# A change to a kernel

A Trainium2 kernel in raw Bass. Each change is traced through the code before it is run; then its result is given, and at the end why.

## The kernel

This version passes the check below. Parts that the changes do not touch are left out, as marked.

~~~python
import concourse.bass as bass
from concourse import mybir
from contextlib import ExitStack
def xattn_moe_kernel(nc, x, ctx, mask, Ws, W, w, b, Wcw, bcw, Wcb, bcb, gate_w, gate_b, w1, b1, w2, b2, out):
    fp32 = mybir.dt.float32
    i32 = mybir.dt.int32
    u32 = mybir.dt.uint32
    f32r = mybir.dt.float32r
    ALU = mybir.AluOpType
    ACT = mybir.ActivationFunctionType
    X = mybir.AxisListType.X
    ds = bass.ds
    P = 128
    B, S, D = x.shape
    T = ctx.shape[1]
    E, _, FF = w1.shape
    DC = D // P
    NI = S // P
    NF = FF // P
    TOK = B * S
    CAP = -(-5 * TOK // (4 * E))
    NS = CAP // P
    assert NS * P == CAP and NF % 8 == 0 and B % 2 == 0
    G = 4
    NG = -(-T // G)
    TP = NG * G
    HB_ = B // 2
    EPS = 1e-5
    NEG = 1e30
    BIG = 1.0e6
    MAGIC = 1597463007.0
    PAY = D + 4
    QF = 2
# ... lines 34 to 39 left out
    with st:
        def sb(name, shape, dt=fp32):
            return st.enter_context(nc.sbuf_tensor(name, shape, dt))
        def sem(name):
            return st.enter_context(nc.semaphore(name))
        def phase():
            return st.enter_context(ExitStack())
        def part(stack, name, shape, dt=fp32):
# ... lines 48 to 55 stand in the diff
        ones = sb("ones", [P, P])
        onesel = sb("onesel", [P, G, G])
        wsel = sb("wsel", [P, G, G])
        w_col = sb("w_col", [P, DC])
        b_col = sb("b_col", [P, DC])
# ... lines 61 to 67 stand in the diff
        active = sb("active", [T, B])
        kpos = sb("kpos", [T, 4, B])
# ... lines 70 to 73 left out
        counts = sb("counts", [1, 4, B])
        ctl = sb("ctl", [1, 2, B], i32)
# ... lines 76 to 86 stand in the diff
        ws_in = sb("ws_in", [P, 2, NI])
# ... lines 88 to 93 stand in the diff
        top = sb("top", [P, 2, NI])
        psum_e = sb("psum_e", [P, NI])
        run = sb("run", [P, NI + 1, E])
        cume = sb("cume", [P, 2, NI, E])
        pos = sb("pos", [P, 4, NI])
        out_idx = sb("out_idx", [P, NS], u32)
        load_n = sb("load_n", [1, 3, E])
# ... lines 101 to 117 stand in the diff
        perm = part(prelude, "perm", [T, B, T])
        wc_wide = part(prelude, "wc_wide", [P, 2, DC, P])
# ... lines 120 to 137 stand in the diff
        b2wide = part(experts, "b2wide", [P, 2, D])
        relu_out = part(experts, "relu_out", [P, QF, CAP])
# ... lines 140 to 143 left out
        w2h = [part(experts, f"w2h{k}", [P, QF, D], f32r) for k in (0, 1)]
        w2l = [part(experts, f"w2l{k}", [P, QF, D], f32r) for k in (0, 1)]
# ... lines 146 to 152 stand in the diff
        bankY = PS[:, 0:NS, :]
# ... lines 154 to 169 stand in the diff
        s_xn = sem("xn_ready")
        s_afull = sem("bankA_filled")
        s_afree = sem("bankA_read")
# ... lines 173 to 179 left out
        s_zs = sem("scores_shifted")
        s_exp = sem("exp_done")
# ... lines 182 to 189 stand in the diff
        s_cnt = sem("expert_counts_ready")
        s_slot = sem("slots_ready")
        s_store = [sem(f"x2_stored_{k}") for k in (0, 1)]
# ... lines 193 to 213 left out
        s_dn = sem("unit_added_to_output")
        s_u = sem("residual_rows_ready")
# ... lines 216 to 230 stand in the diff
            engine.wait_ge(semaphore, value)
# ... lines 232 to 262 stand in the diff
                sp.dma_start(b2wide[:, ds(e % 2, 1), :].rearrange("p k d -> p (k d)"),
                             b2[ds(e, 1), :].broadcast_to([P, D])).then_inc(s_b2, 16)
# ... lines 265 to 270 stand in the diff
                    sp.wait_ge(s_w1l, j + 1)
                    load_w1(e_to, i_to, k)
                    if rows:
                        sp.wait_ge(s_yr, e * NS + 1)
                        load_rows(e + 1)
                    sp.wait_ge(s_w2l, j + 1)
# ... lines 277 to 288 left out
            for k in (0, 1):
                sp.wait_ge(s_store[k], HB_ * 16 + 16)
            sp.wait_ge(s_yo, E * NS * 16)
            sp.wait_ge(s_blank, 16)
        @block.gpsimd
        def _(pool):
            pool.memset(ones[:, :], 1.0).then_inc(s_const, 1)
            pool.memset(ident[:, :], 0.0).then_inc(s_const, 1)
            pool.memset(blank[:, :], 0.0).then_inc(s_const, 1)
            pool.memset(onesel[:, :, :], 0.0).then_inc(s_const, 1)
            pool.memset(txtT[:, :, :, T:TP], 0.0).then_inc(s_const, 1)
# ... lines 300 to 315 left out
            pool.affine_select(out=ident[:, :], in_=ident[:, :], compare_op=ALU.not_equal, fill=1.0,
                               base=0, pattern=[[-1, P]], channel_multiplier=1).then_inc(s_const, 1)
            pool.affine_select(out=triu[:, :], in_=ones[:, :], compare_op=ALU.is_ge, fill=0.0,
                               base=0, pattern=[[1, P]], channel_multiplier=-1).then_inc(s_const, 1)
            pool.affine_select(out=onesel[:, :, :], in_=onesel[:, :, :], compare_op=ALU.not_equal, fill=1.0,
                               base=0, pattern=[[1, G], [-1, G]], channel_multiplier=0).then_inc(s_const, 1)
            pool.memset(blank[:, PAY - 1:PAY], BIG).then_inc(s_const, 1)
            pool.wait_ge(s_const, 17)
            pool.dma_start(buf.rearrange("(s p) d -> p s d", p=P),
                           blank[:, None, :].broadcast_to([P, E * NS, PAY])).then_inc(s_blank, 16)
            pool.sem_inc(s_payfree, 2)
            for k in (0, 1):
                pool.sem_inc(s_store[k], 16)
            pool.sem_inc(s_yfree, 1)
            pool.wait_ge(s_blank, 16)
            def batch(bb, k):
                wait_apart(pool, s_slot, bb + 1)
                for i in range(NI):
                    pool.indirect_dma_start(buf, bass.IndirectOffsetOnAxis(ap=slot_idx[k][:, i:i + 1], axis=0),
                                            pay[k][:, i, :], None, bounds_check=E * CAP - 1,
                                            oob_is_err=False).then_inc(s_scat, 16)
                pool.wait_ge(s_scat, (bb + 1) * NI * 16)
                pool.sem_inc(s_payfree, 1)
# ... lines 339 to 341 left out
            for k in (0, 1):
                pool.wait_ge(s_store[k], HB_ * 16 + 16)
# ... lines 344 to 352 left out
        def _(act):
            act.dma_start(gw_rows[:, :], gate_w).then_inc(s_ldw, 16)
            act.dma_start(b1rows[:, :], b1.rearrange("e (f p) -> (e f) p", p=P)).then_inc(s_ldw, 16)
            act.dma_start(w_col[:, :], w.rearrange("(c p) o -> p (c o)", p=P),
                          allow_slow_non_contiguous=True).then_inc(s_ldw, 16)
            act.dma_start(b_col[:, :], b.rearrange("o (c p) -> p (o c)", p=P),
                          allow_slow_non_contiguous=True).then_inc(s_ldw, 16)
            act.dma_start(wc_col[:, 0, :], Wcw.rearrange("o (c p) -> p (o c)", p=P),
                          allow_slow_non_contiguous=True).then_inc(s_ldw, 16)
            act.dma_start(wc_col[:, 1, :], Wcb.rearrange("o (c p) -> p (o c)", p=P),
                          allow_slow_non_contiguous=True).then_inc(s_ldw, 16)
            act.dma_start(bc_col[:, 0:1], bcw.rearrange("(a o) -> a o", a=1).broadcast_to([P, 1])).then_inc(s_ldw, 16)
            act.dma_start(bc_col[:, 1:2], bcb.rearrange("(a o) -> a o", a=1).broadcast_to([P, 1])).then_inc(s_ldw, 16)
            act.dma_start(gb_row[:, :], gate_b.rearrange("(a o) -> a o", a=1).broadcast_to([P, E])).then_inc(s_ldw, 16)
            f = 0
            def filled():
# ... lines 369 to 442 stand in the diff
                act.wait_ge(s_up, HP * j + HP)
                act.activation(w1h[k][:, :, :], w1s[k][:, :, :], ACT.Copy).then_inc(s_w1h, 1)
            def w2_high(j, k, n):
                act.wait_ge(s_w2[k], (n + 1) * 16)
                act.wait_ge(s_dn, j + 1)
                act.activation(w2h[k][:, :, :], w2s[k][:, :, :], ACT.Copy).then_inc(s_w2h, 1)
            def hidden(j):
                for m in range(HP):
                    act.wait_ge(s_hl, HP * j + m + 1)
                    wait_apart(act, s_up, HP * (j + 2) + m + 1)
                    for f in ([m] if m < QF else range(QF)):
                        src, cols = (bankH[f], slice(0, WIDE)) if m < QF else                             (bankH4[:, f * P:(f + 1) * P], slice(WIDE, CAP))
                        ins = act.activation(relu_out[:, f, cols], src, ACT.Relu, bias=b1T[:, ds(j * QF + f, 1)])
                    ins.then_inc(s_hf, 1)
            def x_high(fill, e, s, bank):
                act.wait_ge(s_xf, fill + 1)
                act.activation(xh[:, ds(e % 2, 1), :, ds(s * P, P)].rearrange("p k c n -> p (k c) n"),
                               bankH[bank].rearrange("p (c n) -> p c n", c=DC), ACT.Copy).then_inc(s_xh, 1)
# ... lines 461 to 505 left out
        def _(dve):
            def wait(engine, semaphore, value):
                engine.wait_ge(semaphore, value)
            class Chain:
                def __init__(self, semaphore, base):
                    self.semaphore, self.base, self.n = semaphore, base, 0
                def link(self, ins, apart=False):
                    self.n += 1
                    ins.then_inc(self.semaphore, 1)
                    (wait_apart if apart else wait)(dve, self.semaphore, self.base + self.n)
# ... lines 516 to 518 left out
            dve.sem_inc(s_up, 2 * HP)
            dve.sem_inc(s_hf, HP)
# ... lines 521 to 527 stand in the diff
            dve.wait_ge(s_preA2, 1)
            cnt_cum, cnt_all = bankT[0:T, 0:B], bankT[:, B:2 * B]
# ... lines 530 to 550 left out
            dve.nop().then_inc(s_ctl, 1)
            pre.link(dve.memset(bankT, 0.0))
            dve.wait_ge(s_ldw, 9 * 16)
            for m in (0, 1):
# ... lines 555 to 592 stand in the diff
                with dve.Fori(0, n) as g:
                    kk = k0 + g
                    for t in range(G):
                        dve.wait_ge(s_h, kk * G + t + 1)
                        dve.wait_ge(s_hfree, kk * G + t + 3)
                        chain = Chain(s_gch, kk * 2 * G + 2 * t)
# ... lines 599 to 602 left out
                        dve.scalar_tensor_tensor(part, h_ring[:, t, 3, :], w_col[:, 3:4], part,
                                                 ALU.mult, ALU.add).then_inc(s_sum, 1)
                    dve.wait_ge(s_hfree, kk * G + G + G)
                    dve.wait_ge(s_row, kk + 1)
# ... lines 607 to 614 stand in the diff
                    return r[:, ds(bb, 1), :].broadcast_to([P, NI, T])
                ep.link(dve.tensor_tensor(z[:, :, :], rT, key_row(bias_row), ALU.add))
# ... lines 617 to 622 stand in the diff
                ep.link(dve.tensor_tensor(pw[:, 1, :, :], prob[:, :, :], key_row(cb_row), ALU.mult))
                dve.reciprocal(rden[:, :], nd[:, 0, :])
# ... lines 625 to 657 stand in the diff
                ep.link(dve.tensor_tensor(eq[:, :, :], lg[:, :, :], top_wide, ALU.is_equal))
                ep.link(dve.tensor_tensor(eq[:, :, :], eq[:, :, :], erev[:, None, :].broadcast_to([P, NI, E]), ALU.mult))
# ... lines 660 to 671 stand in the diff
                ep.link(dve.tensor_tensor(cume[:, 0, :, :], cnt, run[:, 0:NI, :], ALU.add))
                ep.link(dve.tensor_tensor(cume[:, 0, :, :], cume[:, 0, :, :], onehot[:, :, :], ALU.mult))
                ep.link(dve.tensor_tensor(cume[:, 1, :, :], onehot[:, :, :],
                                          ebase[:, None, :].broadcast_to([P, NI, E]), ALU.mult))
                ep.link(dve.tensor_reduce(pos[:, 0:2, :], cume[:, :, :, :], X, ALU.add))
# ... lines 677 to 691 stand in the diff
                                       tile_edge[:, :, :], ALU.is_gt))
            fin.link(dve.tensor_reduce(load_n[:, 1, :], past_tile[:, :, :], X, ALU.add))
# ... lines 694 to 706 left out
            def hidden(j, k):
                for m in range(HP):
                    part_of = (slice(None), m, slice(0, WIDE)) if m < QF else (slice(None), slice(None), slice(WIDE, CAP))
                    src, high, low = relu_out[part_of], hh[k][part_of], hl[k][part_of]
                    dve.wait_ge(s_dn, j + 1)
                    dve.wait_ge(s_hf, HP * (j + 1) + m + 1)
                    dve.tensor_copy(high, src).then_inc(s_hh, 1)
                    dve.wait_ge(s_hh, HP * j + m + 1)
                    dve.tensor_tensor(low, src, high.bitcast(fp32), ALU.subtract).then_inc(s_hl, 1)
            def x_rows(fill, e, s, b):
# ... lines 717 to 721 left out
                dve.tensor_scalar(hx[b][:, :], tile(0, D), tile(D, D + 1), tile(D + 1, D + 2),
                                  ALU.subtract, ALU.mult).then_inc(s_hx, 1)
            def x_low(fill, e, s, bank):
                dve.wait_ge(s_xh, fill + 1)
                cols = [q[:, ds(e % 2, 1), :, ds(s * P, P)].rearrange("p k c n -> p (k c) n") for q in (xh, xl)]
                dve.tensor_tensor(cols[1], bankH[bank].rearrange("p (c n) -> p c n", c=DC), cols[0].bitcast(fp32),
                                  ALU.subtract).then_inc(s_xl, 1)
# ... lines 729 to 737 left out
            def finish(e):
# ... lines 739 to 741 left out
                for s in range(NS):
                    dve.scalar_tensor_tensor(y_out[:, s, :], bankY[:, s, :], rows[:, s, D + 2:D + 3], y_out[:, s, :],
                                             ALU.mult, ALU.add).then_inc(s_yr, 1)
# ... lines 745 to 783 left out
        def _(pe):
            pe.wait_ge(s_const, 17)
# ... lines 786 to 792 stand in the diff
                nonlocal f
# ... lines 794 to 800 stand in the diff
                    ins = pe.matmul(bk[:, c * T:(c + 1) * T], ctx_sb[:, n, c * P:(c + 1) * P], perm[:, n, :],
                                    start=True, stop=True)
                ins.then_inc(s_preA, 1)
            for hf in (0, 1):
                bk = bank()
# ... lines 806 to 808 left out
                ins.then_inc(s_preA, 1)
# ... lines 810 to 812 left out
            pe.wait_ge(s_preF, B)
            for m in (0, 1):
                for hf in (0, 1):
                    bk = bank()
                    for c in range(DC):
# ... lines 818 to 823 stand in the diff
                    for c in range(DC):
                        ins = pe.matmul(bk[:, 0:HB_ * T], Ws_sb[:, c, c2 * P:(c2 + 1) * P], keys(c, hf),
# ... lines 826 to 859 stand in the diff
                k0 = pe.value_load(ctl[0:1, 1, ds(bb, 1)], min_val=0, max_val=B * NG)
                with pe.Fori(0, n) as g:
                    kk = k0 + g
                    pe.wait_ge(s_rfree, kk + 1)
                    bk = bankR[:, ds(kk % 2, 1), :].rearrange("p a f -> p (a f)")
                    for t in range(G):
                        wait_apart(pe, s_h, kk * G + t + 1)
                        pe.matmul(bk, wsel[:, t, :], h_ring[:, t, 0, :], start=(t == 0), stop=False)
                        wait_apart(pe, s_sum, kk * G + t + 1)
                        pe.matmul(bk, onesel[:, t, :], partial[:, t % 2, :], start=False,
                                  stop=(t == G - 1)).then_inc(s_hfree, 1)
                    wait_apart(pe, s_rfree, kk + 3)
                    for i in range(NI):
# ... lines 873 to 904 stand in the diff
                    emit(NW - 1)
# ... lines 906 to 958 left out
            def expert(e, last):
                n = pe.value_load(tiles_ctl[0:1, ds(e, 1)], min_val=1, max_val=NS)
                base = (e + 1) * len(FILLS)
# ... lines 962 to 1003 left out
~~~

## The check

Each version is built for the chip and then run in the instruction-level simulator with its race detector on. The run must end, and the outputs must be finite and agree with the reference within bounds. A version can fail by a data race, a semaphore race, a deadlock, NaN or inf, wrong values, a read of memory that it has not written, or a refusal by the build. The simulator fills memory that was never written with NaN and refuses most reads of bytes that still belong to an earlier tile.

## Change 1, to the kernel above

~~~diff
--- before.py
+++ after.py
@@ -48,8 +48,6 @@
             return stack.enter_context(nc.sbuf_tensor(name, shape, dt))[(slice(None),) * len(shape)]
         b1T = sb("b1T", [P, E * NF])
         tiles_ctl = sb("tiles_ctl", [1, E], i32)
-        w1s = [sb(f"w1s{k}", [P, DC, QF * P]) for k in (0, 1)]
-        w2s = [sb(f"w2s{k}", [P, QF, D]) for k in (0, 1)]
         slot_idx = [sb(f"slot_idx{k}", [P, NI], u32) for k in (0, 1)]
         ident = sb("ident", [P, P])
         triu = sb("triu", [P, P])
@@ -61,7 +59,6 @@
         wc_col = sb("wc_col", [P, 2, DC])
         bc_col = sb("bc_col", [P, 2])
         gwT = sb("gwT", [P, DC, E])
-        gw_rows = sb("gw_rows", [E, D])
         gb_row = sb("gb_row", [P, E])
         mask_i = sb("mask_i", [T, B], i32)
         maskf = sb("maskf", [T, B])
@@ -76,11 +73,16 @@
         erev = sb("erev", [P, E])
         ebase = sb("ebase", [P, E])
         tokid = sb("tokid", [P, NI])
-        ln_st = sb("ln_st", [P, NI, 6])
-        ln_mv = sb("ln_mv", [P, NI, 2])
-        ln_v = sb("ln_v", [P, NI])
-        ln_y = sb("ln_y", [P, NI], i32)
-        ln_t = sb("ln_t", [P, 2, NI])
+        ln_st = sb("ln_st", [P, B, NI, 6])
+        ln_mv = sb("ln_mv", [P, B, NI, 2])
+        mean_x = sb("mean_x", [P, B, NI])
+        var_x = sb("var_x", [P, B, NI])
+        rstd_x = sb("rstd_x", [P, B, NI], i32)
+        std_x = sb("std_x", [P, B, NI])
+        rsq_v = sb("rsq_v", [P, B, NI])
+        rsq_t = sb("rsq_t", [P, 2, B, NI])
+        rstd_2 = sb("rstd_2", [P, 1, NI], i32)
+        affine = sb("affine", [P, 6, NI])
         mx = sb("mx", [P, NI])
         nd = sb("nd", [P, 3, NI])
         rden = sb("rden", [P, NI])
@@ -88,6 +90,8 @@
         ws = sb("ws", [P, 2, NI])
         lg = sb("lg", [P, NI, E])
         lgd = sb("lgd", [P, NI, E])
+        lraw = [sb(f"lraw{k}", [P, 3, NI, E]) for k in (0, 1)]
+        counts_in = sb("counts_in", [P, 3, NI, E])
         lge = sb("lge", [P, NI, E])
         eq = sb("eq", [P, NI, E])
         onehot = sb("onehot", [P, NI, E])
@@ -101,17 +105,6 @@
         tile_edge = sb("tile_edge", [1, E, NS - 1])
         past_tile = sb("past_tile", [1, E, NS - 1])
         attention = phase()
-        x_sb = [part(attention, f"x_sb{k}", [P, NI, D]) for k in (0, 1)]
-        xn = [part(attention, f"xn{k}", [P, NI, D]) for k in (0, 1)]
-        W_sb = part(attention, "W_sb", [P, DC, D])
-        xnT = part(attention, "xnT", [P, DC, S])
-        featT = part(attention, "featT", [P, DC, S])
-        txtT = part(attention, "txtT", [P, DC, B, TP])
-        bias_row = part(attention, "bias_row", [P, B, T])
-        cw_row = part(attention, "cw_row", [P, B, T])
-        cb_row = part(attention, "cb_row", [P, B, T])
-        pay = [part(attention, f"pay{k}", [P, NI, PAY]) for k in (0, 1)]
-        blank = part(attention, "blank", [P, PAY])
         prelude = phase()
         Ws_sb = part(prelude, "Ws_sb", [P, DC, D])
         ctx_sb = part(prelude, "ctx_sb", [T, B, D])
@@ -120,18 +113,30 @@
         ctxT = part(prelude, "ctxT", [P, DC, B, T])
         maskw = part(prelude, "maskw", [T, B, P])
         b1rows = part(prelude, "b1rows", [E * NF, P])
+        gw_rows = part(prelude, "gw_rows", [E, D])
         prelude.close()
         h_ring = part(attention, "h_ring", [P, G, DC, S])
         partial = part(attention, "partial", [P, 2, S])
         rho_rows = part(attention, "rho_rows", [G, S])
-        h2 = part(attention, "h2", [P, NI, D])
-        h2T = part(attention, "h2T", [P, DC, S])
         z = part(attention, "z", [P, NI, T])
         zs = part(attention, "zs", [P, NI, T])
         prob = part(attention, "prob", [P, NI, T])
         pw = part(attention, "pw", [P, 2, NI, T])
+        W_sb = part(attention, "W_sb", [P, DC, D])
+        xn = part(attention, "xn", [P, NI, D])
+        xnT = part(attention, "xnT", [P, DC, S])
+        featT = [part(attention, f"featT{k}", [P, DC, S]) for k in (0, 1)]
+        txtT = part(attention, "txtT", [P, DC, B, TP])
+        bias_row = part(attention, "bias_row", [P, B, T])
+        cw_row = part(attention, "cw_row", [P, B, T])
+        cb_row = part(attention, "cb_row", [P, B, T])
+        blank = part(attention, "blank", [P, PAY])
+        pay = [part(attention, f"pay{k}", [P, NI, PAY]) for k in (0, 1)]
+        x_all = part(attention, "x_all", [P, B, NI, D])
         attention.close()
         experts = phase()
+        w1s = [part(experts, f"w1s{k}", [P, DC, QF * P]) for k in (0, 1)]
+        w2s = [part(experts, f"w2s{k}", [P, QF, D]) for k in (0, 1)]
         xin = part(experts, "xin", [P, 2, NS, PAY])
         hx = [part(experts, f"hx{k}", [P, D]) for k in (0, 1)]
         y_out = part(experts, "y_out", [P, NS, D])
@@ -146,7 +151,8 @@
         hh = [part(experts, f"hh{k}", [P, QF, CAP], f32r) for k in (0, 1)]
         hl = [part(experts, f"hl{k}", [P, QF, CAP], f32r) for k in (0, 1)]
         PS = st.enter_context(nc.psum_tensor("PS", [P, 8, 512], fp32))
-        bankA = [PS[:, 0, :], PS[:, 1, :]]
+        bankA = [PS[:, q, :] for q in (0, 1, 6, 7)]
+        bankP = [PS[:, 2, :], PS[:, 3, :]]
         bankR = PS[0:G, 2:4, :]
         bankT = PS[:, 4, :]
         bankL = PS[:, 5, :]
@@ -154,16 +160,20 @@
         bankH = [PS[:, 5, :], PS[:, 6, :]]
         bankH4 = PS[:, 7, :]
         s_const = sem("const_built")
-        s_ld = sem("keys_and_mask_loaded")
+        s_mask = sem("mask_loaded")
+        s_ctx = sem("keys_loaded")
+        s_Ws = sem("key_projection_loaded")
         s_ldw = sem("small_weights_loaded")
         s_ldW = sem("W_loaded")
-        s_x = [sem(f"x_loaded_{k}") for k in (0, 1)]
+        s_x = [sem(f"x_loaded_{n}") for n in range(B)]
         s_blank = sem("slots_blanked")
         s_pre = sem("prelude_dve_step")
         s_preA = sem("prelude_bank_filled")
         s_preF = sem("prelude_bank_read")
         s_preA2 = sem("attended_keys_counted")
         s_perm = sem("permutations_built")
+        s_gw = sem("gate_weights_transposed")
+        s_gwr = sem("gate_weights_in_sbuf")
         s_wide = sem("wide_columns_built")
         s_ctl = sem("group_counts_ready")
         s_ln = sem("ln_chain")
@@ -182,8 +192,8 @@
         s_wsin = sem("gates_in_ready")
         s_ws = sem("gates_ready")
         s_x2 = sem("x2_ready")
-        s_h2 = sem("h2_ready")
-        s_log = sem("logits_ready")
+        s_lraw = sem("raw_logits_ready")
+        s_lread = sem("bankL_read")
         s_lgd = sem("logits_shifted")
         s_lge = sem("logits_exp_done")
         s_oh = sem("onehot_ready")
@@ -216,15 +226,16 @@
         s_yr = sem("expert_output_read")
         s_oidx = sem("token_numbers_ready")
         s_yo = sem("expert_rows_written")
+        rawL = bankL[:, 0:NI * E].rearrange("p (i e) -> p i e", i=NI)
+        cntL = bankL[:, NI * E:3 * NI * E].rearrange("p (q i e) -> p q i e", q=2, i=NI)
         def z_half(rows, hf):
             return rows[:, hf * HB_:(hf + 1) * HB_, :].rearrange("p b t -> p (b t)")
         WIDE = NW * P
         HP = QF + 1
         FILLS = [s for p in range(NU // 2 - 1) for s in (p, p + 2)]
         assert sorted(set(FILLS)) == list(range(NS))
-        PRE_FILLS = B + 2 + 4 + 2 * DC + 2
-        EPI_STEPS = 39
-        LN_STEPS = 13
+        PRE_FILLS = B + 2 + 4 + 2 * DC + 1
+        EPI_STEPS = 43
         def wait_apart(engine, semaphore, value):
             value = value if isinstance(value, int) else engine.to_reg(value)
             engine.wait_ge(s_const, 1)
@@ -232,31 +243,32 @@
         block = st.enter_context(nc.Block())
         @block.sync
         def _(sp):
-            sp.dma_start(mask_i[:, :], mask.rearrange("b t -> t b"), allow_slow_non_contiguous=True).then_inc(s_ld, 16)
-            sp.dma_start(ctx_sb, ctx.rearrange("b t d -> t b d")).then_inc(s_ld, 16)
-            for k in (0, 1):
-                sp.dma_start(x_sb[k], x[k].rearrange("(i p) d -> p i d", p=P)).then_inc(s_x[k], 16)
-            sp.dma_start(Ws_sb, Ws.rearrange("(c p) e -> p c e", p=P)).then_inc(s_ld, 16)
+            def load_x(n):
+                sp.dma_start(x_all[:, n, :, :], x[n].rearrange("(i p) d -> p i d", p=P)).then_inc(s_x[n], 16)
+            sp.dma_start(mask_i[:, :], mask.rearrange("b t -> t b"), allow_slow_non_contiguous=True)\
+              .then_inc(s_mask, 16)
+            load_x(0)
+            sp.dma_start(ctx_sb, ctx.rearrange("b t d -> t b d")).then_inc(s_ctx, 16)
             sp.dma_start(W_sb[:, :, :], W.rearrange("(c p) e -> p c e", p=P)).then_inc(s_ldW, 16)
+            sp.dma_start(Ws_sb, Ws.rearrange("(c p) e -> p c e", p=P)).then_inc(s_Ws, 16)
+            for n in range(1, B):
+                load_x(n)
             def load_w1(e, i, k):
                 sp.dma_start(w1s[k][:, :, :], w1[ds(e, 1), :, ds(i * QF * P, QF * P)]
                              .rearrange("e (c p) f -> p (e c) f", p=P)).then_inc(s_w1[k], 16)
             def load_w2(e, i, k):
                 sp.dma_start(w2s[k][:, :, :], w2[ds(e, 1), ds(i * QF * P, QF * P), :]
                              .rearrange("e (g p) d -> p (e g) d", p=P)).then_inc(s_w2[k], 16)
-            def batch(bb, k, last):
+            def batch(bb, k):
                 sp.wait_ge(s_x2, bb + 1)
-                if not last:
-                    sp.dma_start(x_sb[k], x[bb + 2].rearrange("(i p) d -> p i d", p=P)).then_inc(s_x[k], 16)
                 sp.dma_start(out[bb].rearrange("(i p) d -> p i d", p=P), pay[k][:, :, 0:D]).then_inc(s_store[k], 16)
+            with sp.Fori(0, HB_) as i:
+                for k in (0, 1):
+                    batch(2 * i + k, k)
+            sp.wait_ge(s_zs, B)
             for k in (0, 1):
                 load_w1(0, k, k)
                 load_w2(0, k, k)
-            with sp.Fori(0, HB_ - 1) as i:
-                for k in (0, 1):
-                    batch(2 * i + k, k, False)
-            for k in (0, 1):
-                batch(B - 2 + k, k, True)
             def load_rows(e):
                 sp.dma_start(xin[:, ds(e % 2, 1), :, :].rearrange("p k s d -> p (k s) d"),
                              buf[ds(e * CAP, CAP), :].rearrange("(s p) d -> p s d", p=P)).then_inc(s_xin, 16)
@@ -265,6 +277,8 @@
             sp.wait_ge(s_slot, B)
             sp.wait_ge(s_scat, B * NI * 16)
             sp.wait_ge(s_tiles, 1)
+            for k in (0, 1):
+                sp.wait_ge(s_store[k], HB_ * 16 + 16)
             load_rows(0)
             def expert(e, last):
                 def ahead(j, i, k, e_to, i_to, rows=False):
@@ -369,74 +383,51 @@
                 nonlocal f
                 f += 1
                 act.wait_ge(s_preA, f)
+                return bankP[(f - 1) % 2]
             for n in range(B):
-                filled()
-                act.activation(ctxT[:, :, n, :], bankA[(f - 1) % 2][:, 0:DC * T].rearrange("p (c t) -> p c t", c=DC),
+                bk = filled()
+                act.activation(ctxT[:, :, n, :], bk[:, 0:DC * T].rearrange("p (c t) -> p c t", c=DC),
                                ACT.Copy).then_inc(s_preF, 1)
             for hf in (0, 1):
-                filled()
-                act.activation(z_half(bias_row, hf), bankA[(f - 1) % 2][:, 0:HB_ * T], ACT.Copy).then_inc(s_preF, 1)
+                bk = filled()
+                act.activation(z_half(bias_row, hf), bk[:, 0:HB_ * T], ACT.Copy).then_inc(s_preF, 1)
             for which in (cw_row, cb_row):
                 for hf in (0, 1):
-                    filled()
-                    act.activation(z_half(which, hf), bankA[(f - 1) % 2][:, 0:HB_ * T], ACT.Copy).then_inc(s_preF, 1)
+                    bk = filled()
+                    act.activation(z_half(which, hf), bk[:, 0:HB_ * T], ACT.Copy).then_inc(s_preF, 1)
             act.wait_ge(s_ldw, 9 * 16)
             for c in range(DC):
                 for hf in (0, 1):
-                    filled()
+                    bk = filled()
                     act.activation(txtT[:, c, hf * HB_:(hf + 1) * HB_, 0:T],
-                                   bankA[(f - 1) % 2][:, 0:HB_ * T].rearrange("p (b t) -> p b t", b=HB_),
+                                   bk[:, 0:HB_ * T].rearrange("p (b t) -> p b t", b=HB_),
                                    ACT.Identity, bias=b_col[:, c:c + 1]).then_inc(s_preF, 1)
-            filled()
-            act.activation(gwT[:, :, :], bankA[(f - 1) % 2][:, 0:DC * E].rearrange("p (c e) -> p c e", c=DC),
-                           ACT.Copy).then_inc(s_preF, 1)
-            filled()
-            act.activation(b1T[:, :], bankA[(f - 1) % 2][:, 0:E * NF], ACT.Copy).then_inc(s_preF, 1)
+            bk = filled()
+            act.activation(b1T[:, :], bk[:, 0:E * NF], ACT.Copy).then_inc(s_preF, 1)
             assert f == PRE_FILLS
-            def feat_evacs(base):
-                for c in range(DC):
-                    act.wait_ge(s_afull, base + c + 1)
-                    act.activation(xnT[:, c, :], bankA[c % 2], ACT.Copy).then_inc(s_afree, 1)
-            def proj_evacs(base):
-                for c in range(DC):
-                    act.wait_ge(s_afull, base + DC + c + 1)
-                    act.activation(featT[:, c, :], bankA[c % 2], ACT.Copy).then_inc(s_afree, 1)
-            feat_evacs(0)
-            proj_evacs(0)
-            act.wait_ge(s_afree, 2 * DC)
             act.wait_ge(s_preF, PRE_FILLS)
             act.wait_ge(s_ctl, 1)
-            def batch(bb, last):
+            def batch(bb, k):
                 n = act.value_load(ctl[0:1, 0, ds(bb, 1)], min_val=1, max_val=NG)
                 k0 = act.value_load(ctl[0:1, 1, ds(bb, 1)], min_val=0, max_val=B * NG)
+                wait_apart(act, s_afree, 2 * DC * (bb + 1))
                 with act.Fori(0, n) as g:
                     for t in range(G):
                         wait_apart(act, s_hfree, (k0 + g) * G + t + 1)
                         for c in range(DC):
-                            ins = act.activation(h_ring[:, t, c, :], featT[:, c, :], ACT.Tanh,
+                            ins = act.activation(h_ring[:, t, c, :], featT[k][:, c, :], ACT.Tanh,
                                                  bias=txtT[:, c, ds(bb, 1), ds(g * G + t, 1)].rearrange("p b t -> p (b t)"))
                         ins.then_inc(s_h, 1)
-                base = 2 * DC + bb * 3 * DC
-                if not last:
-                    feat_evacs(base)
                 act.wait_ge(s_zs, bb + 1)
                 act.activation(prob[:, :, :], zs[:, :, :], ACT.Exp).then_inc(s_exp, 1)
                 act.wait_ge(s_wsin, bb + 1)
                 for m in (0, 1):
                     act.activation(ws[:, m, :], ws_in[:, m, :], ACT.Tanh, bias=bc_col[:, m:m + 1]).then_inc(s_ws, 1)
-                if not last:
-                    proj_evacs(base)
-                    base = base + 2 * DC
-                for c in range(DC):
-                    act.wait_ge(s_afull, base + c + 1)
-                    act.activation(h2T[:, c, :], bankA[c % 2], ACT.Copy).then_inc(s_afree, 1)
                 act.wait_ge(s_lgd, bb + 1)
                 act.activation(lge[:, :, :], lgd[:, :, :], ACT.Exp).then_inc(s_lge, 1)
-                if not last:
-                    act.wait_ge(s_afree, base + DC)
-            with act.Fori(0, B - 1) as bb:
-                batch(bb, False)
-            batch(B - 1, True)
+            with act.Fori(0, HB_) as i:
+                for k in (0, 1):
+                    batch(2 * i + k, k)
             act.wait_ge(s_tiles, 1)
             def w1_high(j, k, n):
                 act.wait_ge(s_w1[k], (n + 1) * 16)
@@ -521,7 +512,7 @@
             dve.sem_inc(s_hl, HP)
             dve.sem_inc(s_dn, 2)
             pre = Chain(s_pre, 0)
-            dve.wait_ge(s_ld, 3 * 16)
+            dve.wait_ge(s_mask, 16)
             dve.wait_ge(s_const, 17)
             pre.link(dve.tensor_copy(maskf[:, :], mask_i[:, :]))
             pre.link(dve.tensor_scalar(active[:, :], maskf[:, :], 0.0, None, ALU.is_gt))
@@ -555,38 +546,66 @@
                 for c in range(DC):
                     dve.tensor_scalar(wc_wide[:, m, c, :], ones[:, :], wc_col[:, m, c:c + 1], None, ALU.mult)
             dve.tensor_scalar(wsel[:, :, :], onesel[:, :, :], w_col[:, 0:1], None, ALU.mult).then_inc(s_wide, 1)
-            def rsqrt(chain, var):
-                y = ln_y[:, :].bitcast(fp32)
-                chain.link(dve.tensor_scalar(ln_v[:, :], var, EPS, None, ALU.add))
-                chain.link(dve.tensor_scalar(ln_y[:, :], ln_v[:, :].bitcast(i32), -0.5, MAGIC, ALU.mult, ALU.add))
+            def rsqrt(chain, y_bits, var, n):
+                v, t0, t1 = rsq_v[:, n, :], rsq_t[:, 0, n, :], rsq_t[:, 1, n, :]
+                y = y_bits.bitcast(fp32)
+                chain.link(dve.tensor_scalar(v, var, EPS, None, ALU.add))
+                chain.link(dve.tensor_scalar(y_bits, v.bitcast(i32), -0.5, MAGIC, ALU.mult, ALU.add))
                 for _ in range(3):
-                    chain.link(dve.tensor_tensor(ln_t[:, 0, :], y, y, ALU.mult))
-                    chain.link(dve.scalar_tensor_tensor(ln_t[:, 1, :], ln_t[:, 0, :], -0.5, ln_v[:, :],
-                                                        ALU.mult, ALU.mult))
-                    chain.link(dve.scalar_tensor_tensor(y, ln_t[:, 1, :], 1.5, y, ALU.add, ALU.mult))
-                return y
-            def moments(chain, src):
-                for i in range(NI - 1):
-                    dve.bn_stats(ln_st[:, i, :], src(i))
-                chain.link(dve.bn_stats(ln_st[:, NI - 1, :], src(NI - 1)), True)
-                for i in range(NI - 1):
-                    dve.bn_aggr(ln_mv[:, i, :], ln_st[:, i, :])
-                chain.link(dve.bn_aggr(ln_mv[:, NI - 1, :], ln_st[:, NI - 1, :]))
-            def ln1(ib, k):
-                chain = Chain(s_ln, (2 * ib + k) * LN_STEPS)
-                dve.wait_ge(s_x[k], (ib + 1) * 16)
-                moments(chain, lambda i: x_sb[k][:, i, :])
-                y = rsqrt(chain, ln_mv[:, :, 1])
+                    chain.link(dve.tensor_tensor(t0, y, y, ALU.mult))
+                    chain.link(dve.scalar_tensor_tensor(t1, t0, -0.5, v, ALU.mult, ALU.mult))
+                    chain.link(dve.scalar_tensor_tensor(y, t1, 1.5, y, ALU.add, ALU.mult))
+                return y, v
+            def moments(chain, batches):
+                for n in batches:
+                    dve.wait_ge(s_x[n], 16)
+                    for i in range(NI):
+                        ins = dve.bn_stats(ln_st[:, n, i, :], x_all[:, n, i, :])
+                chain.link(ins)
+                for n in batches:
+                    for i in range(NI):
+                        ins = dve.bn_aggr(ln_mv[:, n, i, :], ln_st[:, n, i, :])
+                chain.link(ins)
+                some = slice(batches[0], batches[-1] + 1)
+                dve.tensor_copy(mean_x[:, some, :], ln_mv[:, some, :, 0])
+                chain.link(dve.tensor_copy(var_x[:, some, :], ln_mv[:, some, :, 1]))
+                y, v = rsqrt(chain, rstd_x[:, some, :], var_x[:, some, :], some)
+                chain.link(dve.tensor_tensor(std_x[:, some, :], v, y, ALU.mult))
+            def one(tensor, n):
+                return tensor[:, ds(n, 1), :].rearrange("p b i -> p (b i)")
+            def normalise(n):
                 for i in range(NI):
-                    ins = dve.tensor_scalar(xn[k][:, i, :], x_sb[k][:, i, :], ln_mv[:, i, 0:1], y[:, i:i + 1],
+                    ins = dve.tensor_scalar(xn[:, i, :], x_all[:, ds(n, 1), i, :].rearrange("p b d -> p (b d)"),
+                                            one(mean_x, n)[:, i:i + 1], one(rstd_x.bitcast(fp32), n)[:, i:i + 1],
                                             ALU.subtract, ALU.mult)
                 ins.then_inc(s_xn, 1)
-                assert chain.n == LN_STEPS
-            ln1(0, 0)
-            ln1(0, 1)
+            def evac_x(n, c):
+                wait_apart(dve, s_afull, n * 2 * DC + c + 1)
+                dve.tensor_copy(xnT[:, c, :], bankA[c]).then_inc(s_afree, 1)
+            def evac_f(n, k, c):
+                wait_apart(dve, s_afull, n * 2 * DC + DC + c + 1)
+                dve.tensor_copy(featT[k][:, c, :], bankA[c]).then_inc(s_afree, 1)
+            dve.wait_ge(s_gw, 1)
+            dve.tensor_copy(gwT[:, :, :], bankP[1][:, 0:DC * E].rearrange("p (c e) -> p c e", c=DC)).then_inc(s_gwr, 1)
+            moments(pre, [0])
+            normalise(0)
+            for c in range(DC):
+                evac_x(0, c)
+            moments(pre, list(range(1, B)))
+            normalise(1)
+            for c in range(DC):
+                evac_f(0, 0, c)
+            dve.wait_ge(s_lraw, 1)
+            dve.tensor_copy(lraw[0][:, 0, :, :], rawL).then_inc(s_lread, 1)
             dve.wait_ge(s_preF, B + 2)
             pre.link(dve.tensor_scalar(bias_row[:, :, :], bias_row[:, :, :], -1.0, NEG, ALU.add, ALU.mult))
             dve.wait_ge(s_preF, B + 6)
+            for c in range(DC):
+                evac_x(1, c)
+            for c in range(DC):
+                evac_f(1, 1, c)
+            dve.wait_ge(s_lraw, 2)
+            dve.tensor_copy(lraw[1][:, 0, :, :], rawL).then_inc(s_lread, 1)
             def groups(bb):
                 n = dve.value_load(ctl[0:1, 0, ds(bb, 1)], min_val=1, max_val=NG)
                 k0 = dve.value_load(ctl[0:1, 1, ds(bb, 1)], min_val=0, max_val=B * NG)
@@ -607,8 +626,7 @@
                     dve.tensor_copy(rho_rows[:, :], bankR[:, ds(kk % 2, 1), :].rearrange("p a f -> p (a f)"))\
                        .then_inc(s_rfree, 1)
                 dve.wait_ge(s_row, k0 + n + 1)
-            def epilogue(ib, k, last):
-                bb = 2 * ib + k
+            def epilogue(bb, ib, k, last):
                 ep = Chain(s_ep, bb * EPI_STEPS)
                 rT = bankT.rearrange("p (i t) -> p i t", i=NI)[:, :, 0:T]
                 def key_row(r):
@@ -617,6 +635,9 @@
                 ep.link(dve.tensor_reduce(mx[:, :], z[:, :, :], X, ALU.max))
                 dve.tensor_tensor(zs[:, :, :], z[:, :, :], mx[:, :][:, :, None].broadcast_to([P, NI, T]),
                                   ALU.subtract).then_inc(s_zs, 1)
+                if not last:
+                    for c in range(DC):
+                        evac_x(bb + 2, c)
                 dve.wait_ge(s_exp, bb + 1)
                 dve.tensor_reduce(nd[:, 0, :], prob[:, :, :], X, ALU.add)
                 ep.link(dve.tensor_tensor(pw[:, 0, :, :], prob[:, :, :], key_row(cw_row), ALU.mult))
@@ -625,33 +646,37 @@
                 ep.link(dve.tensor_reduce(nd[:, 1:3, :], pw[:, :, :, :], X, ALU.add))
                 dve.tensor_tensor(ws_in[:, :, :], nd[:, 1:3, :], rden[:, None, :].broadcast_to([P, 2, NI]),
                                   ALU.mult).then_inc(s_wsin, 1)
+                if not last:
+                    evac_f(bb + 2, k, 0)
+                mean, var = one(mean_x, bb), one(var_x, bb)
+                rstd, std = one(rstd_x.bitcast(fp32), bb), one(std_x, bb)
+                gate, shift = ws[:, 0, :], ws[:, 1, :]
+                scale, offset, tmp, sq, to_h2 = (affine[:, q, :] for q in range(5))
+                dve.wait_ge(s_ws, 2 * bb + 2)
+                ep.link(dve.tensor_tensor(tmp, gate, rstd, ALU.mult))
+                dve.tensor_scalar(scale, tmp, 1.0, None, ALU.add)
+                ep.link(dve.tensor_tensor(sq, tmp, mean, ALU.mult))
+                ep.link(dve.tensor_tensor(offset, shift, sq, ALU.subtract))
                 dve.wait_ge(s_payfree, bb + 1)
                 dve.wait_ge(s_store[k], ib * 16 + 16)
-                dve.wait_ge(s_ws, 2 * bb + 2)
                 for i in range(NI):
-                    ins = dve.tensor_scalar(pay[k][:, i, 0:D], xn[k][:, i, :], ws[:, 0, i:i + 1], ws[:, 1, i:i + 1],
-                                            ALU.mult, ALU.add)
-                ep.link(ins)
-                for i in range(NI):
-                    ins = dve.tensor_tensor(pay[k][:, i, 0:D], pay[k][:, i, 0:D], x_sb[k][:, i, :], ALU.add)
-                ep.link(ins)
-                dve.nop().then_inc(s_x2, 1)
-                moments(ep, lambda i: pay[k][:, i, 0:D])
-                y = rsqrt(ep, ln_mv[:, :, 1])
-                for i in range(NI):
-                    ins = dve.tensor_scalar(h2[:, i, :], pay[k][:, i, 0:D], ln_mv[:, i, 0:1], y[:, i:i + 1],
-                                            ALU.subtract, ALU.mult)
-                ins.then_inc(s_h2, 1)
-                dve.tensor_copy(pay[k][:, :, D], ln_mv[:, :, 0])
+                    ins = dve.tensor_scalar(pay[k][:, i, 0:D], x_all[:, ds(bb, 1), i, :].rearrange("p b d -> p (b d)"),
+                                            scale[:, i:i + 1], offset[:, i:i + 1], ALU.mult, ALU.add)
+                ins.then_inc(s_x2, 1)
+                ep.link(dve.tensor_tensor(sq, scale, scale, ALU.mult))
+                dve.tensor_tensor(pay[k][:, :, D], mean, shift, ALU.add)
+                ep.link(dve.tensor_tensor(tmp, sq, var, ALU.mult))
+                y, _ = rsqrt(ep, rstd_2[:, :, :], tmp[:, None, :], slice(0, 1))
+                y = y.rearrange("p b i -> p (b i)")
                 dve.tensor_copy(pay[k][:, :, D + 1], y)
                 dve.tensor_copy(pay[k][:, :, D + 3], tokid[:, :])
-                ep.link(dve.tensor_scalar(pos[:, 3, :], tokid[:, :], float(S), None, ALU.add))
-                ep.link(dve.tensor_copy(tokid[:, :], pos[:, 3, :]))
-                if not last:
-                    ln1(ib + 1, k)
-                dve.wait_ge(s_log, bb + 1)
-                ep.link(dve.tensor_tensor(lg[:, :, :], bankL[:, 0:NI * E].rearrange("p (i e) -> p i e", i=NI),
-                                          gb_row[:, None, :].broadcast_to([P, NI, E]), ALU.add))
+                ep.link(dve.tensor_tensor(to_h2, scale, y, ALU.mult))
+                ep.link(dve.tensor_tensor(to_h2, to_h2, std, ALU.mult))
+                if not last:
+                    evac_f(bb + 2, k, 1)
+                raw = lraw[k][:, 0, :, :]
+                ep.link(dve.tensor_tensor(lg[:, :, :], raw, to_h2[:, :, None].broadcast_to([P, NI, E]), ALU.mult))
+                ep.link(dve.tensor_tensor(lg[:, :, :], lg[:, :, :], gb_row[:, None, :].broadcast_to([P, NI, E]), ALU.add))
                 ep.link(dve.tensor_reduce(top[:, 0, :], lg[:, :, :], X, ALU.max))
                 top_wide = top[:, 0, :][:, :, None].broadcast_to([P, NI, E])
                 dve.tensor_tensor(lgd[:, :, :], lg[:, :, :], top_wide, ALU.subtract).then_inc(s_lgd, 1)
@@ -660,12 +685,21 @@
                 ep.link(dve.tensor_reduce(top[:, 1, :], eq[:, :, :], X, ALU.max))
                 dve.tensor_tensor(onehot[:, :, :], eq[:, :, :], top[:, 1, :][:, :, None].broadcast_to([P, NI, E]),
                                   ALU.is_equal).then_inc(s_oh, 1)
+                ep.link(dve.tensor_scalar(pos[:, 3, :], tokid[:, :], float(S), None, ALU.add))
+                ep.link(dve.tensor_copy(tokid[:, :], pos[:, 3, :]))
+                if not last:
+                    evac_f(bb + 2, k, 2)
                 dve.wait_ge(s_lge, bb + 1)
                 ep.link(dve.tensor_reduce(psum_e[:, :], lge[:, :, :], X, ALU.add))
                 dve.reciprocal(pay[k][:, :, D + 2], psum_e[:, :])
                 dve.wait_ge(s_cnt, bb + 1)
-                cnt = bankL[:, 64:64 + NI * E].rearrange("p (i e) -> p i e", i=NI)
-                tot = bankL[:, 128:128 + NI * E].rearrange("p (i e) -> p i e", i=NI)
+                if not last:
+                    dve.wait_ge(s_lraw, bb + 3)
+                    dve.tensor_copy(lraw[k][:, 0, :, :], rawL)
+                chain_in = dve.tensor_copy(counts_in[:, 1:3, :, :], cntL)
+                chain_in.then_inc(s_lread, 1)
+                wait_apart(dve, s_lread, bb + 3)
+                cnt, tot = counts_in[:, 1, :, :], counts_in[:, 2, :, :]
                 ep.link(dve.tensor_copy(run[:, 0, :], run[:, NI, :]))
                 for i in range(NI):
                     ep.link(dve.tensor_tensor(run[:, i + 1, :], run[:, i, :], tot[:, i, :], ALU.add))
@@ -677,15 +711,19 @@
                 ep.link(dve.tensor_scalar(pos[:, 2, :], pos[:, 0, :], float(CAP), BIG, ALU.is_gt, ALU.mult))
                 ep.link(dve.scalar_tensor_tensor(pos[:, 3, :], pos[:, 0, :], -1.0, pos[:, 1, :], ALU.add, ALU.add))
                 dve.tensor_tensor(slot_idx[k][:, :], pos[:, 3, :], pos[:, 2, :], ALU.add).then_inc(s_slot, 1)
+                if not last:
+                    evac_f(bb + 2, k, 3)
                 assert ep.n == EPI_STEPS, ep.n
             dve.sem_inc(s_row, 1)
             with dve.Fori(0, HB_ - 1) as i:
                 for k in (0, 1):
+                    dve.wait_ge(s_afull, 2 * DC * (2 * i + k + 1) + DC)
+                    normalise(2 * i + k + 2)
                     groups(2 * i + k)
-                    epilogue(i, k, False)
+                    epilogue(2 * i + k, i, k, False)
             for k in (0, 1):
                 groups(B - 2 + k)
-                epilogue(HB_ - 1, k, True)
+                epilogue(B - 2 + k, HB_ - 1, k, True)
             fin = Chain(s_fin, 0)
             fin.link(dve.tensor_copy(load_n[:, 0, :], run[0:1, NI, :]))
             fin.link(dve.tensor_tensor(past_tile[:, :, :], load_n[:, 0, :][:, :, None].broadcast_to([1, E, NS - 1]),
@@ -786,7 +824,40 @@
             pe.wait_ge(s_pre, 2)
             pe.matmul(bankT[0:T, 0:B], triu[0:T, 0:T], active[:, :], start=True, stop=True)
             pe.matmul(bankT[:, B:2 * B], ones[0:T, :], active[:, :], start=True, stop=True).then_inc(s_preA2, 1)
-            pe.wait_ge(s_ld, 3 * 16)
+            gate_cols = bankP[1]
+            pe.wait_ge(s_ldw, 9 * 16)
+            for c in range(DC):
+                ins = pe.transpose(gate_cols[:, c * E:(c + 1) * E], gw_rows[:, c * P:(c + 1) * P], ident[0:E, 0:E])
+            ins.then_inc(s_gw, 1)
+            def transposed(n):
+                pe.wait_ge(s_xn, n + 1)
+                for c in range(DC):
+                    if not (isinstance(n, int) and n == 0):
+                        wait_apart(pe, s_afree, n * 2 * DC - DC + c + 1)
+                    for i in range(NI):
+                        ins = pe.transpose(bankA[c][:, i * P:(i + 1) * P], xn[:, i, c * P:(c + 1) * P], ident[:, :])
+                    ins.then_inc(s_afull, 1)
+            def raw_logits(n):
+                wait_apart(pe, s_afree, n * 2 * DC + DC)
+                if not (isinstance(n, int) and n == 0):
+                    pe.wait_ge(s_lread, n)
+                for i in range(NI):
+                    for c in range(DC):
+                        ins = pe.matmul(bankL[:, i * E:(i + 1) * E], xnT[:, c, i * P:(i + 1) * P], gwT[:, c, :],
+                                        start=(c == 0), stop=(c == DC - 1))
+                ins.then_inc(s_lraw, 1)
+            def project(chunks):
+                for c2 in chunks:
+                    for c in range(DC):
+                        ins = pe.matmul(bankA[c2], W_sb[:, c, c2 * P:(c2 + 1) * P], xnT[:, c, :],
+                                        start=(c == 0), stop=(c == DC - 1))
+                    ins.then_inc(s_afull, 1)
+            transposed(0)
+            pe.wait_ge(s_gwr, 1)
+            pe.wait_ge(s_ldW, 16)
+            raw_logits(0)
+            project(range(DC))
+            pe.wait_ge(s_ctx, 16)
             pe.wait_ge(s_perm, 1)
             f = 0
             def bank():
@@ -794,7 +865,7 @@
                 f += 1
                 if f > 2:
                     pe.wait_ge(s_preF, f - 2)
-                return bankA[(f - 1) % 2]
+                return bankP[(f - 1) % 2]
             for n in range(B):
                 bk = bank()
                 for c in range(DC):
@@ -818,6 +889,7 @@
                         ins = pe.matmul(bk[:, 0:HB_ * T], wc_wide[:, m, c, :], keys(c, hf),
                                         start=(c == 0), stop=(c == DC - 1))
                     ins.then_inc(s_preA, 1)
+            pe.wait_ge(s_Ws, 16)
             for c2 in range(DC):
                 for hf in (0, 1):
                     bk = bank()
@@ -826,34 +898,12 @@
                                         start=(c == 0), stop=(c == DC - 1))
                     ins.then_inc(s_preA, 1)
             bk = bank()
-            pe.wait_ge(s_ldw, 9 * 16)
-            for c in range(DC):
-                ins = pe.transpose(bk[:, c * E:(c + 1) * E], gw_rows[:, c * P:(c + 1) * P], ident[0:E, 0:E])
-            ins.then_inc(s_preA, 1)
-            bk = bank()
             pe.transpose(bk[:, 0:E * NF], b1rows[:, :], ident[:, :]).then_inc(s_preA, 1)
             assert f == PRE_FILLS
             pe.wait_ge(s_preF, PRE_FILLS)
-            def take(u, first=False):
-                if not first:
-                    pe.wait_ge(s_afree, u - 1)
-            def features(base, k, bb, first):
-                pe.wait_ge(s_xn, bb + 1)
-                for c in range(DC):
-                    take(base + c, first and c < 2)
-                    for i in range(NI):
-                        ins = pe.transpose(bankA[c % 2][:, i * P:(i + 1) * P], xn[k][:, i, c * P:(c + 1) * P], ident[:, :])
-                    ins.then_inc(s_afull, 1)
-                for c2 in range(DC):
-                    take(base + DC + c2)
-                    for c in range(DC):
-                        if c2 == 0:
-                            pe.wait_ge(s_afree, base + c + 1)
-                        ins = pe.matmul(bankA[c2 % 2], W_sb[:, c, c2 * P:(c2 + 1) * P], xnT[:, c, :],
-                                        start=(c == 0), stop=(c == DC - 1))
-                    ins.then_inc(s_afull, 1)
-            pe.wait_ge(s_ldW, 16)
-            features(0, 0, 0, True)
+            transposed(1)
+            raw_logits(1)
+            project(range(DC))
             pe.wait_ge(s_ctl, 1)
             def batch(bb, k, last):
                 n = pe.value_load(ctl[0:1, 0, ds(bb, 1)], min_val=1, max_val=NG)
@@ -873,32 +923,22 @@
                         ins = pe.matmul(bankT[:, ds(g * G + i * P, G)], rho_rows[:, i * P:(i + 1) * P],
                                         ident[0:G, 0:G], start=True, stop=True)
                     ins.then_inc(s_row, 1)
-                base = 2 * DC + bb * 3 * DC
-                if not last:
-                    features(base, 1 - k, bb + 1, False)
-                    base = base + 2 * DC
-                pe.wait_ge(s_h2, bb + 1)
-                for c in range(DC):
-                    take(base + c)
-                    for i in range(NI):
-                        ins = pe.transpose(bankA[c % 2][:, i * P:(i + 1) * P], h2[:, i, c * P:(c + 1) * P], ident[:, :])
-                    ins.then_inc(s_afull, 1)
-                pe.wait_ge(s_afree, base + DC)
-                for i in range(NI):
-                    for c in range(DC):
-                        ins = pe.matmul(bankL[:, i * E:(i + 1) * E], h2T[:, c, i * P:(i + 1) * P], gwT[:, c, :],
-                                        start=(c == 0), stop=(c == DC - 1))
-                ins.then_inc(s_log, 1)
+                if not last:
+                    transposed(bb + 2)
+                    raw_logits(bb + 2)
+                    project(range(DC - 1))
                 pe.wait_ge(s_oh, bb + 1)
+                pe.wait_ge(s_lread, bb + 2)
                 oh = onehot[:, :, :].rearrange("p i e -> p (i e)")
-                pe.matmul(bankL[:, 64:64 + NI * E], triu[:, :], oh, start=True, stop=True)
-                pe.matmul(bankL[:, 128:128 + NI * E], ones[:, :], oh, start=True, stop=True).then_inc(s_cnt, 1)
+                pe.matmul(bankL[:, NI * E:2 * NI * E], triu[:, :], oh, start=True, stop=True)
+                pe.matmul(bankL[:, 2 * NI * E:3 * NI * E], ones[:, :], oh, start=True, stop=True).then_inc(s_cnt, 1)
+                if not last:
+                    project([DC - 1])
             with pe.Fori(0, HB_ - 1) as i:
                 for k in (0, 1):
                     batch(2 * i + k, k, False)
-            batch(B - 2, 0, False)
-            batch(B - 1, 1, True)
-            pe.wait_ge(s_slot, B)
+            for k in (0, 1):
+                batch(B - 2 + k, k, True)
             pe.wait_ge(s_tiles, 1)
             def by_tiles(n, emit):
                 with pe.If(n < NW):
~~~

### Trace

1. The diff, hunk by hunk.
 - Allocation: `w1s`, `w2s` move into `experts`; `gw_rows` moves into `prelude`. LayerNorm scratch grows to `[P, B, NI]` tiles, and `lraw` and `counts_in` are new. `x_sb`, `h2` and `h2T` go. `W_sb`, `xn`, `xnT`, `featT`, `txtT`, the rows, `blank`, `pay` and the new `x_all` are now allocated after `prelude.close()`.
 - PSUM: `bankA` becomes banks 0, 1, 6, 7; `bankP` is banks 2, 3; `rawL` and `cntL` are views of bank 5.
 - Semaphores: `s_ld` splits into `s_mask`, `s_ctx`, `s_Ws`; `s_x` has B entries; `s_gw`, `s_gwr`, `s_lraw`, `s_lread` are new; `s_h2` and `s_log` go.
 - SP: all loads are issued at the start, `w1s`/`w2s` loads wait for `s_zs` = B, and `load_rows(0)` gains `s_store` waits.
 - ACT: the transpose and projection evacuations leave; `featT[k]` is read after an `s_afree` wait.
 - DVE: moments are computed up front, `evac_x`/`evac_f` are added, and the epilogue becomes algebraic with 43 links.
 - PE: `transposed`, `raw_logits`, `project`; the wait on `s_slot` goes.

2. Does the algebra hold? x2 = x·(1 + gate·rstd) + shift − gate·rstd·mean, which is `scale` and `offset`. Its mean is mean + shift and its variance is scale²·var. The normalised x2 equals xn·std·scale·y, so `raw * to_h2 + gb_row` gives the logits. `std_x` is (var+EPS)·rstd, the right root.

3. Does the link count meet `EPI_STEPS = 43`? The old 39 fits NI = 4, so S = 512. New: five through `nd`, three for `tmp`, `sq`, `offset`, two for `sq` and `tmp`, eleven in `rsqrt`, two `to_h2`, two `lg`, then `top`, `eq`, `eq`, `top` (29), `pos` and `tokid` (31), `psum_e` (32), five for `run` (37), three `cume`, and three `pos`: 43. The assert holds.

4. Can `bankA` be overwritten early? `transposed(n)` waits for `s_afree` at 8n−4+c+1: 5..8 for n = 1, given by `evac_f(0, 0, c)`; 21..24 for n = 3, given during epilogue 0. `project` follows `raw_logits`, which waits for 8n+4, all four `evac_x`. For the last, n = B−1, the same formula is met by epilogue B−4. Ordered.

5. Does bank 5 collide? `raw_logits(n)` needs `s_lread` ≥ n, and the count matmuls need bb+2. DVE adds two at the start and one per epilogue: at bb = 0 the counts see 2, and `raw_logits(3)` needs 3, which follows the copies of `rawL` and `cntL`. DVE's own wait for bb+3 matches, the last batch included. Bank 3 is also safe: `gate_cols` is released by `pe.wait_ge(s_gwr, 1)` before `bank()` reaches it.

6. Are `xn` and `featT` reused too soon? At bb = 0 DVE waits for `s_afull` ≥ 12 before `normalise(2)`, which is `transposed(1)` complete; at bb = 1 for 20. `evac_f(bb + 2, k, 0)` follows `groups(bb)`, which waits for every `s_h` of that batch, so ACT has finished reading `featT[k]`.

7. Is there a cycle? DVE's `evac_x(bb+2)` needs PE to leave `groups` and see `s_xn` = bb+3, given before DVE's `groups`. Projections 0 to 2 precede PE's `s_oh` wait, matching `evac_f` 0, 1, 2; projection 3 follows the counts, matching the last `evac_f`. It drains.

8. Do the early weight loads land on live bytes? `w1s` and `w2s` take 16384 bytes at the `experts` base, inside `h_ring` (4·4·512·4 = 32768). `sp.wait_ge(s_zs, B)` comes after DVE's last `s_row` wait, hence after the last reads of `h_ring`. Closed. Expert lines that would order later tiles against `pay` are partly left out.

9. The new order after `prelude.close()` needs the same test: does `W_sb`, loaded at the start, share bytes with prelude tiles? The stack reuses addresses, so `h_ring` begins where `Ws_sb` began.
 - Dimensions: D is not printed. `w_col[:, 3:4]` and the four-bank `bankA[c]` give DC = 4, D = 512. `b1rows[:, :]` transposed with the full `ident` gives E·NF = 128.
 - NS·128 = 5·B·512/(4E), and `bankY` at banks 0 to NS−1 must stay below `bankH` at 5; the WIDE = 512 plus 128 split suggests NS = 5, hence B = E. With FF = 4D, E = 8 and B = 8.
 - T is not printed. The halves `HB_ * T` are needed only when 8·T exceeds 512, so T is above 64; the pad `T:TP` says T is not a multiple of 4. T = 77 fits.

10. Prelude bytes with B = 8, T = 77: `Ws_sb` 8192, `ctx_sb` 16384, `perm` 2464, `wc_wide` 4096, `ctxT` 9856, `maskw` 4096 make 45088; `b1rows` runs to 45600; `gw_rows` runs to 47648.
 Attention bytes before `W_sb`: `h_ring` 32768, `partial` 4096, `rho_rows` 2048, `z`, `zs`, `prob` 1232 each, `pw` 2464, together 45072. So `W_sb` spans 45072 to 53264 and covers `b1rows` and `gw_rows`. Padding by 32 or 64 bytes moves both ends by little. In general the overlap starts once 35328 + 160T exceeds 38912 + 80T, that is T ≥ 45. For the old layout the question did not arise: `W_sb` was allocated before `prelude` and `gw_rows` was permanent.

11. Does any wait order those accesses? SP issues `sp.dma_start(W_sb[:, :, :], ...)` with no wait before it. ACT issues `act.dma_start(gw_rows[:, :], gate_w)` and the `b1rows` load, also with no wait. PE reads `gw_rows` after `s_ldw` only, and `b1rows` at the end of the prelude, while it needs `W_sb` for `project(0)` and again later. The Trainium skill's DMA page says transfers on the shared engines are ordered only by completion semaphores. Here no semaphore stands between the two writes, nor between W's write and PE's read of the gate rows.

12. Remaining places. `x_all` ends near 187776 bytes plus a few KiB of permanent tiles, below about 208 KiB. `rstd_x.bitcast(fp32)` acts on a handle rather than a slice; the printed lines do not decide that. Removing PE's `s_slot` wait is covered by `s_tiles`, which follows DVE's last epilogue.

13. Weighing: the main-loop hand-offs close. The fault is the address overlap of `W_sb` with `gw_rows` and `b1rows`, met by the first DMAs on every schedule if T is 45 or more with B = 8. The forecast is a reported data race between the W load and the small-weight loads or their PE reads; wrong values would follow only behind that. The remaining doubt is the inferred T and B.

Verdict before the run: it fails with a data race (chance of passing: 33 in 100).

### Result

The version failed with a data race.

~~~text
RaceCondition: Single-core race (core 0)
WRITE(W_sb) without proper synchronization with prior op WRITE(gw_rows) that updates small_weights_loaded to 16, but this WRITE only waited on small_weights_loaded >= 0. Both are SDMA packets (numbered per (queue, engine) ring, over the whole run, in the order their producers registered them): prior is packets on HWDGE queue of Activation (qActDynamicHW) engines 0,1,2,3,4,5,6,7 (#0 on engine 0); current is packets on HWDGE queue of SP (qSPDynamicHW) engines 0,1,2,3,4,5,6,7,8,9,10,11,12,13,14,15 (#3 on engine 0): different DMA queues, and nothing but a waited semaphore orders packets across que [cut]
Prior Instruction I-457 : ACT DMACopy out=[dt.float32@gw_rows_set:[[512, 8], [1, 512]]] in=[dt.float32@in_L0_ffn_gate_w_dram_set:[[512, 8], [1, 512]]] queue=qActDynamicHW mode=Copy oob_is_err=True cce_op=AluOpType.bypass single_packet=False ant_dge_precooked=True  update:S[small_weights_loaded]+=16
Current Instruction I-55 :  SP DMACopy out=[dt.float32@W_sb_set:[[2048, 128], [512, 4], [1, 512]]] in=[dt.float32@in_L0_xattn_W_dram_set:[[512, 128], [65536, 4], [1, 512]]] queue=qSPDynamicHW mode=Copy oob_is_err=True cce_op=AluOpType.bypass single_packet=False ant_dge_precooked=True  update:S[W_loaded]+=16
~~~

## Trying a fix

Steps 10 and 11 found this: W_sb's load (SP, I-55) writes over gw_rows' load (ACT, I-457), having waited only for small_weights_loaded >= 0. A repair must place every tile written early above the prelude. featT1 is written after it, so it can fill the gap.

~~~diff
--- before.py
+++ after.py
@@ -123,8 +123,9 @@
         prob = part(attention, "prob", [P, NI, T])
         pw = part(attention, "pw", [P, 2, NI, T])
+        featT1 = part(attention, "featT1", [P, DC, S])
         W_sb = part(attention, "W_sb", [P, DC, D])
         xn = part(attention, "xn", [P, NI, D])
         xnT = part(attention, "xnT", [P, DC, S])
-        featT = [part(attention, f"featT{k}", [P, DC, S]) for k in (0, 1)]
+        featT = [part(attention, "featT0", [P, DC, S]), featT1]
         txtT = part(attention, "txtT", [P, DC, B, TP])
         bias_row = part(attention, "bias_row", [P, B, T])
~~~

W_sb moves up 8192 bytes, to 53264, above the prelude's end near 47648; the total and every tile from txtT on stay. featT1 is first written after s_afull from project for batch 1, which follows PE's wait for PRE_FILLS, hence all prelude reads. The doubts are the inferred T and B, and a race the first one hid, likeliest between the last reads of pay and expert tiles with left-out ordering lines. Passing is more likely than not. Chance of passing: 71 in 100.

The patched version passed the check.

The run confirms that the overlap was the fault and that no race hid behind it; the patched version was not run on a chip. The patch cures: disjoint bytes, no added wait, no overlap given up. "A repair must place every tile written early above the prelude" is too strong: the bytes need only be disjoint or the accesses ordered, so permanent `gw_rows`, `b1rows` and `maskw` are another repair, untried. A wait before the W load for the last read of `b1rows` would block, because PE waits for `s_ldW` before it reaches that read. The doubt about `pay` guessed at left-out lines.

## Why change 1 failed

The deciding rule, in the message and on the Trainium skill's DMA page, is that only a waited completion semaphore orders transfers on different queues. Before the change `W_sb` was allocated ahead of `prelude` and `gw_rows` was permanent, so their bytes were disjoint and the unwaited loads needed no order. A chip would be harmed too: either load may overwrite the other (not run).

The trace in hindsight. Steps 10 and 11 decided it and hold: the byte overlap, then two loads without waits. Step 9 guesses T = 77 and infers B = 8; the message confirms E = 8 and D = 512, and the reported race confirms the overlap but not T itself. Step 12's `s_tiles` claim rests on left-out lines. Its `rstd_x.bitcast(fp32)` doubt is settled: the kernel was built. The likely second overlap, `b1rows` with `W_sb`, is not named by the message; by the trace's sums the patched version moves `W_sb` clear of it as well. Step 10 leaves out that, by its own unpadded sums, `W_sb` at 45072 also covers the last 16 bytes of `maskw`, which ends at 45088; the padding, which is not printed, may part them, and the patch clears this too.

To carry over. When tiles are reordered around a closed allocation scope, add up both layouts in bytes. Check that any later tile, whether a DMA or an engine writes it, either misses the bytes of every tile of the closed scope or is first written in an order after that tile's last write and read.
